# A change to a kernel

A Trainium2 kernel in raw Bass. Each change is traced through the code before it is run; then its result is given, and at the end why.

## The inputs

From the reference program:

~~~python
kernel_name = 'mk_prb_d1_jaxref_r4_3da668'
~~~

The reference program's inputs, by name, type and shape:

~~~text
L0_attn_x: float32 [4, 1024, 256]
L0_attn_gamma: float32 [256]
L0_attn_W_qkv: float32 [256, 3072]
L0_attn_W_gates: float32 [256, 16]
L0_attn_b_gates: float32 [16]
L0_attn_W_out: float32 [1024, 256]
L0_ffn_wqkv: float32 [2, 256, 1536]
L0_ffn_q_scale: float32 [2, 64]
L0_ffn_k_scale: float32 [2, 64]
L0_ffn_wo: float32 [2, 512, 256]
L0_ffn_ln_g: float32 [2, 256]
L0_ffn_ln_b: float32 [2, 256]
L0_ffn_w1: float32 [2, 256, 1364]
L0_ffn_b1: float32 [2, 1364]
L0_ffn_w2: float32 [2, 682, 256]
L0_ffn_b2: float32 [2, 256]
~~~

## The kernel

This version passes the check below. Parts that the changes do not touch are left out, as marked.

~~~python
from contextlib import ExitStack
import numpy as np
from concourse import mybir
F32 = mybir.dt.float32
F32R = mybir.dt.float32r
ALU = mybir.AluOpType
ACT = mybir.ActivationFunctionType
AXIS = mybir.AxisListType
P = 128
D = 256
CT = D // P
DH = 64
SEQ = 1024
BATCH = 4
TILES = 4
CHUNK = TILES * P
HALVES = SEQ // CHUNK
CHUNKS = BATCH * HALVES
PAIRS = 4
GROUP = 2 * PAIRS
GC = GROUP * DH
UNITS = 2 * PAIRS
HI, LO = 0, 1
# ... lines 24 to 26 left out
A_HEADS, A_WINDOW = 16, 64
A_GROUPS = A_HEADS // GROUP
# ... lines 29 to 36 left out
class Count:
    def __init__(self, sem, before, steps, sizes, unit=1, credit=0):
        self.sem, self.unit, self.credit = sem, unit, credit
        self.first0, self.before = numbered(before, sizes)
# ... lines 41 to 54 left out
def attention_phase(nc, x, gamma, w_qkv, w_gates, b_gates, w_out, masks, identity, normed, hidden, attended):
    with ExitStack() as ctx:
        def sb(name, shape, dt=F32):
            return ctx.enter_context(nc.sbuf_tensor("a_" + name, shape, dt))
        BLOCKS = HALVES * A_GROUPS
        NU = BLOCKS * UNITS
        NP = BLOCKS * PAIRS
        K0 = P - A_WINDOW
# ... lines 63 to 65 left out
        wgate = sb("wgate", [P, 2, CT, A_HEADS], F32R)
# ... lines 67 to 71 left out
        minus_half = sb("minus_half", [P, TILES])
# ... lines 73 to 80 left out
        prob = sb("prob", [P, 2, 2, 2, 2 * P])
        y_tok = sb("y_tok", [P, TILES, D])
# ... lines 83 to 89 left out
        gate = sb("gate", [P, HALVES, TILES, A_HEADS])
        row_max = sb("row_max", [P, 2, 2, 2])
        neg_max = sb("neg_max", [P, 2, 2, 2])
# ... lines 93 to 99 stand in the diff
        prepare = {2: "load_x", 4: "norm_stats", 5: "norm_apply", 6: "rms_sum", 7: "rms_scale", 9: "rms_apply",
                   13: "transpose_x", 15: "gates"}
        steps = []
        for s in range(NU + 3):
            k, r = divmod(s, UNITS)
            if s < NU:
                steps.append(("scores", s))
# ... lines 107 to 122 left out
            if r % 2 == 1 and k < A_GROUPS:
                steps.append(("keep_keys", s // 2))
            if r % 2 == 1 and A_GROUPS - 1 <= k < BLOCKS - 1:
                steps.append(("keys_back", PAIRS * (k + 1) + r // 2))
            if r == 2 and k < BLOCKS:
                steps.append(("project_v", k))
            for h in range(HALVES):
# ... lines 130 to 136 stand in the diff
        highs = {kind: n for kind, n in fills.items() if kind not in ("project_out", "gates")}
        filled = count("filled", fills)
        hi_taken = count("hi_taken", highs)
# ... lines 140 to 159 left out
        rms_ready = count("rms_ready", {"rms_scale": 1})
        x_ready = count("x_ready", {"rms_apply": 1})
        gate_biased = count("gate_biased", {"gates": 1})
        gate_exped = count("gate_exped", {"gates": 1})
        gate_plus_1 = count("gate_plus_1", {"gates": 1})
        gated = count("gated", {"gates": 1})
        keys_kept = count("keys_kept", {"keep_keys": 1}, unit=16, credit=1)
        keys_back = count("keys_back", {"keys_back": 1}, unit=16, credit=1)
# ... lines 168 to 174 stand in the diff
        zero_rows_ready = nc.alloc_semaphore("a_zero_rows_ready")
        zero_rows_stored = nc.alloc_semaphore("a_zero_rows_stored")
# ... lines 177 to 195 stand in the diff
            return (k // A_GROUPS) % HALVES, k % A_GROUPS
        def unit_place(u):
            return u // UNITS, u % UNITS // 2, 2 * (u % 2)
        def values_of(half, group, tile):
            return v_kept[:, group] if tile < 0 or (half == 0 and tile == TILES - 1) else v[:, tile]
        def value_operand(half, group, tile, part, pair, head):
            return values_of(half, group, tile)[:, part, pair, head:head + 2, :].rearrange("p b d -> p (b d)")
# ... lines 203 to 208 left out
        def _(sp):
            sp.dma_start(ident[:], identity).then_inc(consts_loaded, 16)
            sp.dma_start(mask[:], masks.rearrange("s p k -> p s k")[:, :, K0:2 * P]).then_inc(consts_loaded, 16)
            sp.dma_start(gamma_row[:], gamma.unsqueeze(0).broadcast_to([P, D])).then_inc(consts_loaded, 16)
            sp.dma_start(bgate_row[:], b_gates.unsqueeze(0).broadcast_to([P, A_HEADS])).then_inc(consts_loaded, 16)
            for each in (y_stored, keys_kept, keys_back):
                sp.sem_inc(each.sem, 1)
            def load_x(it, h):
                if it is not None:
                    sp.wait_ge(filled.sem, filled.past(it, ("transpose_x", h - 1), CT - 1) if h else filled.upto(it, -1))
                sequence, half = prepared(it, h)
                sp.dma_start(x_tok[:], tokens_of(x, sequence, half)).then_inc(x_loaded.sem, 16)
            def store_normed(it, h):
                sp.wait_ge(x_normed.sem, x_normed.past(it, ("norm_apply", h)))
                sequence, half = prepared(it, h)
# ... lines 224 to 236 stand in the diff
                    if kind == "load_x":
                        load_x(it, a)
                    elif kind == "norm_apply":
                        store_normed(it, a)
                    elif kind == "load_y":
                        sp.wait_ge(y_stored.sem, y_stored.upto(it, a - 1))
                        sp.sem_inc(sp_carried, 1)
                        sp.dma_start(y_tok[:], tokens_of(x, it, a)).then_inc(y_loaded.sem, 16)
                    elif kind == "keep_keys":
                        sp.wait_ge(emptied.sem, emptied.past(it, ("project_qk", a), 1) if a >= PAIRS else emptied.upto(it, -1))
# ... lines 247 to 250 left out
                    elif kind == "keys_back":
                        k, pair = divmod(a, PAIRS)
                        sp.wait_ge(scored.sem, scored.past(it, ("scores", UNITS * (k - 1) + 2 * pair + 1)))
                        sp.wait_ge(keys_back.sem, keys_back.upto(it, keys_back.number(it, step) - 1))
                        sp.dma_start(kT[:, :, pair, 0:A_WINDOW].bitcast(F32), k_kept[:, k % A_GROUPS, :, pair, :].bitcast(F32)).then_inc(keys_back.sem, 16)
                    elif kind == "project_out" and a % A_GROUPS == A_GROUPS - 1:
                        sp.wait_ge(emptied.sem, emptied.past(it, step, TILES - 1))
                        sp.dma_start(tokens_of(attended, it, a // A_GROUPS), y_tok[:]).then_inc(y_stored.sem, 16)
            sp.wait_ge(y_stored.sem, y_stored.upto(BATCH, -1))
            sp.wait_ge(normed_stored.sem, normed_stored.upto(BATCH, -1))
            sp.wait_ge(zero_rows_stored, 16 * 2)
        @block.gpsimd
        def _(pool):
            pool.memset(zero_rows[:], 0.0).then_inc(zero_rows_ready, 1)
            pool.memset(minus_half[:], -0.5)
            pool.memset(kT[:, :, :, 0:A_WINDOW].bitcast(F32), 0.0)
            for t in range(TILES):
                for part in (HI, LO):
                    pool.memset(v[:, t, part, :, ZERO, :].bitcast(F32), 0.0)
            for group in range(A_GROUPS):
                for part in (HI, LO):
                    pool.memset(v_kept[:, group, part, :, ZERO, :].bitcast(F32), 0.0)
            pool.wait_ge(stage_emptied, len(pieces))
            pool.memset(prob[:, :, :, :, 0:K0], 0.0).then_inc(zeroed, 1)
            def power(it, h):
                pool.wait_ge(var_ready.sem, var_ready.past(it, ("norm_stats", h)))
                nc.gpsimd.tensor_tensor(rstd[:], rstd[:], minus_half[:], ALU.pow).then_inc(rstd_ready.sem, 1)
            def rms_power(it, h):
                pool.wait_ge(ms_ready.sem, ms_ready.past(it, ("rms_scale", h)))
                nc.gpsimd.tensor_tensor(rms[:], rms[:], minus_half[:], ALU.pow).then_inc(rms_ready.sem, 1)
            pool.wait_ge(zeroed, 1)
            power(None, HALVES - 1)
            rms_power(None, HALVES - 1)
            with pool.Fori(0, BATCH) as it:
                for kind, a in steps:
                    if kind == "norm_stats":
                        power(it, a)
                    elif kind == "rms_scale":
                        rms_power(it, a)
                    elif kind == "weigh":
                        for head in (0, 1):
                            pool.wait_ge(weighed.sem, weighed.past(it, (kind, a), head))
                            part = prob[:, a % 2, head, :, K0:2 * P]
# ... lines 294 to 296 left out
        def _(pe):
# ... lines 298 to 306 left out
            def transpose_x(it, h):
                pe.wait_ge(x_ready.sem, x_ready.past(it, ("rms_apply", h)))
# ... lines 309 to 313 left out
            def gates(it, h):
                pe.wait_ge(emptied.sem, emptied.past(it, ("transpose_x", h), CT - 1))
                out = take_bank(it, filled.number(it, ("gates", h)))
                for t in range(TILES):
                    last = products(out[:, t * A_HEADS:(t + 1) * A_HEADS], lambda c, part: xT[:, part, c, t * P:(t + 1) * P],
                                    lambda c, part: wgate[:, part, c, :], CT)
                last.then_inc(filled.sem, 1)
            def project_qk(it, a):
                k, pair = divmod(a, PAIRS)
                _, group = half_group(k)
                if k % A_GROUPS == 0 and pair == 0:
                    pe.wait_ge(emptied.sem, emptied.past(it, ("transpose_x", k // A_GROUPS - 1), CT - 1))
                for which in (0, 1):
                    out = take_bank(it, filled.number(it, ("project_qk", a), which))
                    col = which * A_INNER + (group * PAIRS + pair) * P
                    products(out[:], lambda c, part: wqkv[:, part, c, col:col + P], lambda c, part: xT[:, part, c, :],
# ... lines 330 to 339 stand in the diff
                    if kind == "project_qk":
                        project_qk(it, a)
                    elif kind == "scores":
                        k, pair, tile = unit_place(a)
                        half, group = half_group(k)
                        if tile == 0:
                            pe.wait_ge(emptied.sem, emptied.past(it, ("project_qk", PAIRS * k + pair), 1) if k else emptied.upto(it, -1))
                            if half:
                                pe.wait_ge(keys_back.sem, keys_back.past(it, ("keys_back", PAIRS * k + pair)))
# ... lines 349 to 365 left out
                    elif kind == "values":
                        k, pair = divmod(a, PAIRS)
# ... lines 368 to 376 left out
                    elif kind == "project_v":
                        _, group = half_group(a)
                        for t in range(TILES):
                            out = take_bank(it, filled.number(it, (kind, a), t))
                            col = 2 * A_INNER + group * GC
                            products(out[:], lambda c, part: xT[:, part, c, t * P:(t + 1) * P], lambda c, part: wqkv[:, part, c, col:col + GC],
                                     CT).then_inc(filled.sem, 1)
                    elif kind == "project_out":
                        _, group = half_group(a)
                        pe.wait_ge(o_emptied.sem, o_emptied.past(it, ("values", PAIRS * (a + 1) - 1)))
# ... lines 387 to 394 left out
        def high_targets(it, kind, a):
            if kind == "project_qk":
                k, pair = divmod(a, PAIRS)
                _, group = half_group(k)
                return [lambda part: q_o[:, group, part, pair, :], lambda part: kT[:, part, pair, A_WINDOW:A_WINDOW + CHUNK]]
            if kind == "project_v":
# ... lines 401 to 404 left out
            assert kind == "transpose_x"
            return [(lambda part, c=c: xT[:, part, c, :]) for c in range(CT)]
# ... lines 407 to 415 stand in the diff
                    act.wait_ge(filled.sem, filled.upto(it, n))
                    nc.scalar.activation(place(HI), like(bank[n % 3], place(HI)), ACT.Copy).then_inc(hi_taken.sem, 1)
            def rms_sum(it, h):
                act.wait_ge(x_normed.sem, x_normed.past(it, ("norm_apply", h)))
                for t in range(TILES):
                    if it is not None or t:
                        act.wait_ge(squared.sem, squared.upto(it, squared.number(it, ("rms_sum", h), t) - 1))
                    nc.scalar.activation(square[:], x_tok[:, t, :], ACT.Square, accum_out=sumsq[:, t:t + 1]).then_inc(squared.sem, 1)
# ... lines 424 to 434 stand in the diff
                        act.wait_ge(keys_kept.sem, keys_kept.past(it, ("keep_keys", a - PAIRS)))
                    if kind in highs:
                        take_high(it, kind, a)
# ... lines 438 to 445 left out
                    elif kind == "values":
                        _, group = half_group(a // PAIRS)
                        act.wait_ge(o_filled.sem, o_filled.past(it, (kind, a)))
                        nc.scalar.activation(q_o[:, group, HI, a % PAIRS, :], o_bank[:], ACT.Copy).then_inc(o_hi_taken.sem, 1)
                    elif kind == "rms_sum":
                        rms_sum(it, a)
                    elif kind == "gates":
                        gates(it, a)
# ... lines 454 to 462 stand in the diff
                    dve.wait_ge(hi_taken.sem, hi_taken.past(it, (kind, a), i))
                    nc.vector.tensor_tensor(place(LO), like(bank[n % 3], place(LO)), place(HI).bitcast(F32), ALU.subtract).then_inc(emptied.sem, 1)
            def norm_stats(it, h):
                dve.wait_ge(x_loaded.sem, x_loaded.past(it, ("load_x", h)))
                for t in range(TILES):
                    last = nc.vector.bn_stats(bn[:, t, :], x_tok[:, t, :])
                last.then_inc(bn_done.sem, 1)
                dve.wait_ge(bn_done.sem, bn_done.past(it, ("norm_stats", h)))
                dve.sem_inc(dve_carried, 1)
                for t in range(TILES):
                    last = nc.vector.bn_aggr(mean_var[:, t, :], bn[:, t, :])
                last.then_inc(aggregated.sem, 1)
                dve.wait_ge(aggregated.sem, aggregated.past(it, ("norm_stats", h)))
                nc.vector.tensor_scalar(rstd[:], mean_var[:, :, 1], 1e-5, None, ALU.add).then_inc(var_ready.sem, 1)
            def norm_apply(it, h):
                dve.wait_ge(rstd_ready.sem, rstd_ready.past(it, ("norm_stats", h)))
                for t in range(TILES):
                    last = nc.vector.tensor_scalar(x_tok[:, t, :], x_tok[:, t, :], mean_var[:, t, 0:1], rstd[:, t:t + 1], ALU.subtract, ALU.mult)
                last.then_inc(x_normed.sem, 1)
            def rms_scale(it, h):
                dve.wait_ge(squared.sem, squared.past(it, ("rms_sum", h), TILES - 1))
                nc.vector.tensor_scalar(rms[:], sumsq[:], 1e-24, 1.0 / D, ALU.max, ALU.mult).then_inc(ms_ready.sem, 1)
            def rms_apply(it, h):
                dve.wait_ge(rms_ready.sem, rms_ready.past(it, ("rms_scale", h)))
                dve.wait_ge(normed_stored.sem, normed_stored.past(it, ("norm_apply", h)))
                for t in range(TILES):
                    last = nc.vector.scalar_tensor_tensor(out=x_tok[:, t, :], in0=x_tok[:, t, :], scalar=rms[:, t:t + 1], in1=gamma_row[:],
                                                          op0=ALU.mult, op1=ALU.mult)
                last.then_inc(x_ready.sem, 1)
            def gates(it, h):
                n = filled.number(it, ("gates", h))
                dve.wait_ge(filled.sem, filled.upto(it, n))
                logits = bank[n % 3][:, 0:TILES * A_HEADS].rearrange("p (t h) -> p t h", t=TILES)
                g = nc.vector.tensor_tensor(gate_in[:], logits, bgate_row[:].unsqueeze(1).broadcast_to([P, TILES, A_HEADS]), ALU.add)
                g.then_inc(gate_biased.sem, 1)
                dve.wait_ge(gate_exped.sem, gate_exped.past(it, ("gates", h)))
                nc.vector.tensor_scalar(gate_in[:], gate_in[:], 1.0, None, ALU.add).then_inc(gate_plus_1.sem, 1)
# ... lines 500 to 514 stand in the diff
                        k, _, tile = unit_place(a)
                        half, _ = half_group(k)
                        dve.wait_ge(scored.sem, scored.past(it, (kind, a)))
                        dve.sem_inc(dve_carried, 1)
                        for head in (0, 1):
                            for t in (0, 1):
                                s = scores[a % 2][head][:, t, K0:2 * P]
# ... lines 522 to 529 left out
                    elif kind == "weigh":
                        k, pair, tile = unit_place(a)
# ... lines 532 to 534 left out
                        for head in (0, 1):
# ... lines 536 to 538 left out
                            nc.vector.tensor_tensor(weight[:, a % 2, head], row_inv[:, a % 2, head],
                                                    gate[:, half, tile:tile + 2, group * GROUP + 2 * pair + head], ALU.mult).then_inc(weighed.sem, 1)
                    elif kind == "values":
                        _, group = half_group(a // PAIRS)
                        dve.wait_ge(o_hi_taken.sem, o_hi_taken.past(it, (kind, a)))
                        nc.vector.tensor_tensor(q_o[:, group, LO, a % PAIRS, :], o_bank[:], q_o[:, group, HI, a % PAIRS, :].bitcast(F32),
                                                ALU.subtract).then_inc(o_emptied.sem, 1)
                    elif kind == "project_out":
# ... lines 547 to 549 left out
                        for t in range(TILES):
                            n = filled.number(it, (kind, a), t)
                            dve.wait_ge(filled.sem, filled.upto(it, n))
                            nc.vector.tensor_tensor(y_tok[:, t, :], bank[n % 3][:, 0:D], y_tok[:, t, :], ALU.add).then_inc(emptied.sem, 1)
# ... lines 554 to 563 left out
F_HEADS, F_WINDOW, F_DEPTH = 8, 128, 2
F_INNER = F_HEADS * DH
HID = D * 4 * 2 // 3
FH = 6
# ... lines 568 to 571 left out
def ffn_phase(nc, layer, state_in, state_out, ahead_out, attended, wqkv_in, q_scale, k_scale, wo_in, ln_g, ln_b, w1_in, b1, w2_in, b2,
              masks, identity, tables_in):
    with ExitStack() as ctx:
        def sb(name, shape, dt=F32):
# ... lines 576 to 589 left out
        minus_half = sb("minus_half", [P, 2 * F_HEADS])
        x_tok = sb("x_tok", [P, TILES, D])
        x1 = sb("x1", [P, TILES, D])
# ... lines 593 to 598 left out
        prob = sb("prob", [P, 2, 2, 2, 2 * P])
# ... lines 600 to 606 left out
        mean_var = sb("mean_var", [P, TILES, 2])
        rstd = sb("rstd", [P, TILES])
        row_max = sb("row_max", [P, 2, 2, 2])
# ... lines 610 to 616 stand in the diff
        o_bank = ctx.enter_context(nc.psum_tensor(f"f{layer}_o_bank", [P, CHUNK], F32))
        y_banks = scores[1]
        steps = []
        for h in range(HALVES):
            u0, p0, t0, j0 = h * UNITS, h * PAIRS, h * TILES, h * FH
            early = {0: [("load_x", h), ("load_tables", h)], 1: [("scale_tables", h)], 2: [("transpose_x", h)], 4: [("load_x1", h)],
                     5: [("rope", t0)], 7: [("rope_sum", t0), ("rope", t0 + 1)]}
# ... lines 624 to 633 left out
            steps += [("project_qk", t0 + 2), ("values", p0 + 2), ("transpose", u0 + 6), ("rope_sum", t0 + 1), ("rope", t0 + 2),
# ... lines 635 to 637 left out
                      ("up", j0), ("rope_sum", t0 + 3)]
            for j in range(1, FH):
                steps.append(("up", j0 + j))
                if j == FH - 1:
                    steps.append(("transpose_qk", t0 + 3))
                steps.append(("down", j0 + j - 1))
                if j == 3 and attended is not None:
# ... lines 645 to 656 stand in the diff
            return Count(sem(name), before, steps, sizes, unit, credit)
        fills = {"project_qk": 2, "project_v": TILES, "project_o": TILES, "transpose": 2, "transpose_x": CT, "transpose_h": CT,
                 "transpose_qk": 2, "up": 2}
        highs = {kind: n for kind, n in fills.items() if kind not in ("project_qk", "project_o", "up")}
        filled = count("filled", fills)
        hi_taken = count("hi_taken", highs)
# ... lines 663 to 698 left out
        downed = count("downed", {"down": 1})
        x2_ready = count("x2_ready", {"out": 2}, credit=1)
        x2_stored = count("x2_stored", {"out": 1}, unit=16, credit=1)
# ... lines 702 to 708 stand in the diff
        zeroed = sem("zeroed")
        pieces = []
        for c in range(CT):
            rows = slice(c * P, (c + 1) * P)
            for c0, c1 in ((0, 2 * F_INNER), (2 * F_INNER, 3 * F_INNER)):
                pieces.append((wqkv_in[rows, c0:c1], wqkv[:, HI, c, c0:c1], wqkv[:, LO, c, c0:c1]))
        pieces.append((wo_in.rearrange("(c p) n -> p c n", p=P), wo[:, HI], wo[:, LO]))
        for c in range(CT):
            rows = slice(c * P, (c + 1) * P)
            for c0, c1 in ((0, HID), (HID, 2 * HID)):
                pieces.append((w1_in[rows, c0:c1], w1[:, HI, c, c0:c1], w1[:, LO, c, c0:c1]))
        for j0, j1, m in ((0, 4, HT), (4, FH - 1, HT), (FH - 1, FH, HL)):
            r0 = j0 * HT
            pieces.append((w2_in[r0:r0 + (j1 - j0) * m, :].rearrange("(j p) n -> p j n", p=m), w2[0:m, HI, j0:j1, :], w2[0:m, LO, j0:j1, :]))
# ... lines 723 to 730 stand in the diff
            return v_kept[:] if tile < 0 or (half == 0 and tile == TILES - 1) else v[:, tile]
        def value_operand(half, tile, part, pair, head):
            return values_of(half, tile)[:, part, pair, head:head + 2, :].rearrange("p b d -> p (b d)")
        def like(source, place):
            if len(place.shape) == 2:
                return source[:]
            if len(place.shape) == 3:
# ... lines 738 to 757 left out
        CONSTS, SCALES = 8, 6
        block = ctx.enter_context(nc.Block())
        @block.sync
        def _(sp):
            sp.sem_inc(x2_stored.sem, 1)
            sp.sem_inc(attended_added.sem, 1)
            def load_x(it, h):
                if it is not None:
                    if attended is None or h == 0:
                        sp.wait_ge(filled.sem, filled.past(it, ("transpose_h", h - 1), CT - 1) if h else filled.upto(it, -1))
# ... lines 768 to 772 left out
            def load_tables(it, h):
                if it is not None:
                    sp.wait_ge(roped.sem, roped.upto(it, h * TILES - 1))
                sp.dma_start(tables[:], tables_in[(h + 1) % HALVES]).then_inc(tables_loaded.sem, 16)
            load_x(None, HALVES - 1)
# ... lines 778 to 786 stand in the diff
                row = row.unsqueeze(0).broadcast_to([P, DH])
                sp.dma_start(scale_rows[:, which, COS, :], row).then_inc(scales_loaded, 16)
                sp.dma_start(scale_rows[:, which, SIN, 0:DH // 2], row[:, DH // 2:DH]).then_inc(scales_loaded, 16)
                sp.dma_start(scale_rows[:, which, SIN, DH // 2:DH], row[:, 0:DH // 2]).then_inc(scales_loaded, 16)
            sp.dma_start(mask[:], masks.rearrange("s p k -> p s k")).then_inc(consts_loaded, 16)
            for row, place in ((ln_g, ln_g_row), (ln_b, ln_b_row), (b2, b2_row)):
                sp.dma_start(place[:], row.unsqueeze(0).broadcast_to([P, D])).then_inc(consts_loaded, 16)
            for which in (0, 1):
                c0, c1 = which * HID, which * HID + (FH - 1) * HT
                sp.dma_start(b1_cols[0:HT, which, 0:FH - 1], b1[c0:c1].rearrange("(j p) -> p j", p=HT), allow_slow_non_contiguous=True).then_inc(consts_loaded, 16)
                sp.dma_start(b1_cols[0:HL, which, FH - 1:FH], b1[c1:c0 + HID].rearrange("(j p) -> p j", p=HL), allow_slow_non_contiguous=True).then_inc(consts_loaded, 16)
# ... lines 798 to 803 stand in the diff
                        load_x(it, a)
                    elif kind == "load_tables":
                        load_tables(it, a)
                    elif kind == "load_x1":
                        sp.wait_ge(x2_stored.sem, x2_stored.upto(it, a - 1))
                        sp.sem_inc(sp_carried, 1)
                        sp.dma_start(x1[:], tokens_of(state_in, it, a, ahead=1)).then_inc(x1_loaded.sem, 16)
# ... lines 811 to 813 left out
                    elif kind == "shift":
                        sp.wait_ge(emptied.sem, emptied.past(it, ("project_o", a), TILES - 1))
                        sp.dma_start(x_tok[1:P, :, P:D], x1[0:P - 1, :, P:D]).then_inc(shifted.sem, 16)
                        sp.dma_start(x_tok[0:1, 1:TILES, P:D], x1[P - 1:P, 0:TILES - 1, P:D]).then_inc(shifted.sem, 16)
# ... lines 818 to 820 left out
                        if a == 0:
                            sp.dma_start(edge[:, 1, :], x1[P - 1:P, TILES - 1, P:D]).then_inc(edge_kept.sem, 16)
                    elif kind == "add_attended":
                        sp.wait_ge(filled.sem, filled.past(it, ("transpose_h", a), CT - 1))
                        sp.dma_start(x_tok[:], tokens_of(attended, it, a)).then_inc(attended_loaded.sem, 16)
                    elif kind == "out":
                        sp.wait_ge(x2_ready.sem, x2_ready.past(it, (kind, a), 1))
                        sp.dma_start(tokens_of(state_out, it, a, ahead=ahead_out), x1[:]).then_inc(x2_stored.sem, 16)
            sp.wait_ge(x2_stored.sem, x2_stored.upto(BATCH, -1))
        @block.gpsimd
        def _(pool):
# ... lines 832 to 839 left out
            last.then_inc(zeroed, 1)
            pool.wait_ge(zeroed, 1)
            def scale_tables(it, h):
                pool.wait_ge(tables_loaded.sem, tables_loaded.past(it, ("load_tables", h)))
# ... lines 844 to 847 left out
            def norms(it, a):
                pool.wait_ge(clamped.sem, clamped.past(it, ("project_qk", a)))
                n = norm[:, a % TILES].rearrange("p i h -> p (i h)")
                nc.gpsimd.tensor_tensor(n, n, minus_half[:], ALU.pow).then_inc(norm_ready.sem, 1)
            def rope(it, a):
                pool.wait_ge(sin_ready.sem, sin_ready.past(it, ("rope", a)))
# ... lines 854 to 865 left out
            pool.wait_ge(consts_loaded, 16 * CONSTS)
            with pool.Fori(0, BATCH) as it:
                for kind, a in steps:
# ... lines 869 to 880 left out
                    elif kind == "ln_stats":
                        pool.wait_ge(var_ready.sem, var_ready.past(it, (kind, a)))
                        nc.gpsimd.tensor_tensor(rstd[:], rstd[:], minus_half[:, 0:TILES], ALU.pow).then_inc(rstd_ready.sem, 1)
                    elif kind == "x1_bias":
# ... lines 885 to 887 left out
                        nc.gpsimd.tensor_tensor(x1[:], x1[:], b2_row[:].unsqueeze(1).broadcast_to([P, TILES, D]), ALU.add).then_inc(x1_biased.sem, 1)
                    elif kind == "add_attended":
                        pool.wait_ge(attended_loaded.sem, attended_loaded.past(it, (kind, a)))
                        pool.wait_ge(x1_biased.sem, x1_biased.past(it, ("x1_bias", a)))
                        nc.gpsimd.tensor_tensor(x1[:], x1[:], x_tok[:], ALU.add).then_inc(attended_added.sem, 1)
        @block.tensor
        def _(pe):
# ... lines 895 to 909 left out
            def prepare(it, kind, a):
                if kind == "transpose_x":
                    pe.wait_ge(x_loaded.sem, x_loaded.past(it, ("load_x", a)))
                    transpose_tok(it, kind, a, x_tok)
                elif kind == "project_qk":
                    if a % TILES == 0:
                        pe.wait_ge(emptied.sem, emptied.past(it, ("transpose_x", a // TILES), CT - 1))
                    for which in (QUERY, KEY):
                        out = take_bank(it, filled.number(it, (kind, a), which))
                        t = a % TILES
                        products(out[:], lambda c, part: actT[:, part, c, t * P:(t + 1) * P],
                                 lambda c, part: wqkv[:, part, c, which * F_INNER:(which + 1) * F_INNER], CT).then_inc(filled.sem, 1)
                elif kind == "project_v":
                    for t in range(TILES):
                        out = take_bank(it, filled.number(it, (kind, a), t))
                        products(out[:], lambda c, part: actT[:, part, c, t * P:(t + 1) * P],
                                 lambda c, part: wqkv[:, part, c, 2 * F_INNER:3 * F_INNER], CT).then_inc(filled.sem, 1)
                elif kind == "transpose_qk":
                    pe.wait_ge(roped.sem, roped.past(it, ("rope_sum", a)))
# ... lines 929 to 934 left out
            for kind, a in before:
                if kind == "project_qk" and a % TILES == 0:
                    pe.wait_ge(stage_emptied, 4)
                prepare(None, kind, a)
            pe.wait_ge(stage_emptied, len(pieces))
            pe.wait_ge(zeroed, 1)
            with pe.Fori(0, BATCH) as it:
                for kind, a in steps:
                    prepare(it, kind, a)
                    if kind == "scores":
                        half, s = divmod(a, UNITS)
                        pair, tile = s // 2, 2 * (s % 2)
# ... lines 947 to 969 left out
                    elif kind == "values":
                        half, pair = divmod(a, PAIRS)
# ... lines 972 to 979 left out
                    elif kind == "project_o":
                        pe.wait_ge(o_emptied.sem, o_emptied.past(it, ("values", PAIRS * (a + 1) - 1)))
# ... lines 982 to 988 left out
                    elif kind == "up":
                        j, m = hidden_of(a)
                        if j == 0:
                            pe.wait_ge(emptied.sem, emptied.past(it, ("transpose_h", a // FH), CT - 1))
                        for i, c0 in enumerate((HID, 0)):
                            out = take_bank(it, filled.number(it, (kind, a), i))
                            col = c0 + j * HT
                            products(out[0:m, :], lambda c, part: w1[:, part, c, col:col + m], lambda c, part: actT[:, part, c, :],
                                     CT).then_inc(filled.sem, 1)
# ... lines 998 to 1009 left out
        def _(act):
            act.sem_inc(exped.sem, 1)
            def take_high(it, kind, a):
                for i, place in enumerate(places_of(kind, a)):
                    n = filled.number(it, (kind, a), i)
                    act.wait_ge(filled.sem, filled.upto(it, n))
                    nc.scalar.activation(place(HI), like(bank[n % 3], place(HI)), ACT.Copy).then_inc(hi_taken.sem, 1)
            def take_raw(it, a):
# ... lines 1018 to 1022 left out
                for which in (QUERY, KEY):
                    act.wait_ge(filled.sem, filled.upto(it, first + which))
                    nc.scalar.activation(qk_tok[:, a % TILES, which, :], bank[(first + which) % 3][:], ACT.Copy)
                    if ("project_qk", a - 1) in (emptied.first0 if it is None else emptied.first):
                        act.wait_ge(emptied.sem, emptied.past(it, ("project_qk", a - 1), which))
                    elif it is not None:
                        act.wait_ge(emptied.sem, emptied.upto(it, -1))
# ... lines 1030 to 1036 stand in the diff
                elif kind == "project_qk":
                    take_raw(None, a)
            with act.Fori(0, BATCH) as it:
                for kind, a in steps:
                    if kind == "transpose_qk" and a == TILES - 1:
                        act.wait_ge(keys_shifted.sem, keys_shifted.past(it, ("shift_keys", 0)))
                    if kind in highs:
# ... lines 1044 to 1053 left out
                    elif kind == "values":
                        act.wait_ge(o_filled.sem, o_filled.past(it, (kind, a)))
                        nc.scalar.activation(q_o[:, HI, a % PAIRS, :], o_bank[:], ACT.Copy).then_inc(o_hi_taken.sem, 1)
                    elif kind == "up":
# ... lines 1058 to 1066 left out
                        nc.scalar.activation(u[0:m, a % 4, HI, :], gu[0:m, a % 2, :], ACT.Copy).then_inc(u_hi.sem, 1)
        @block.vector
        def _(dve):
            dve.sem_inc(o_emptied.sem, 1)
            dve.sem_inc(x2_ready.sem, 1)
            def take_low(it, kind, a):
                for i, place in enumerate(places_of(kind, a)):
                    n = filled.number(it, (kind, a), i)
                    dve.wait_ge(hi_taken.sem, hi_taken.past(it, (kind, a), i))
                    nc.vector.tensor_tensor(place(LO), like(bank[n % 3], place(LO)), place(HI).bitcast(F32), ALU.subtract).then_inc(emptied.sem, 1)
            def sum_squares(it, a):
                for which in (QUERY, KEY):
                    dve.wait_ge(raw_taken.sem, raw_taken.past(it, ("project_qk", a), which))
                    nc.vector.tensor_reduce(norm[:, a % TILES, which, :], square[:, which, :].rearrange("p (h d) -> p h d", d=DH), AXIS.X,
                                            ALU.add).then_inc(emptied.sem, 1)
                dve.wait_ge(emptied.sem, emptied.past(it, ("project_qk", a), KEY))
                nc.vector.tensor_scalar(norm[:, a % TILES], norm[:, a % TILES], 1e-24, None, ALU.max).then_inc(clamped.sem, 1)
            def rope(it, a):
                if a % TILES == 0:
                    dve.wait_ge(tables_ready.sem, tables_ready.past(it, ("scale_tables", a // TILES)))
# ... lines 1087 to 1090 left out
            def rope_sum(it, a):
                place = qk_tok[:, a % TILES]
                dve.wait_ge(cos_ready.sem, cos_ready.past(it, ("rope", a)))
                nc.vector.tensor_tensor(place, place, sin_part[:], ALU.add).then_inc(rope_added.sem, 1)
                dve.wait_ge(norm_ready.sem, norm_ready.past(it, ("project_qk", a)))
                dve.wait_ge(rope_added.sem, rope_added.past(it, ("rope_sum", a)))
                nc.vector.tensor_tensor(by_head(place), by_head(place), norm[:, a % TILES].unsqueeze(3).broadcast_to([P, 2, F_HEADS, DH]),
                                        ALU.mult).then_inc(roped.sem, 1)
            for kind, a in before:
                if kind == "split":
                    _, hi, lo = pieces[a]
                    dve.wait_ge(stage_hi_taken, a + 1)
                    nc.vector.tensor_tensor(lo, stage_of(a), hi.bitcast(F32), ALU.subtract).then_inc(stage_emptied, 1)
# ... lines 1104 to 1111 left out
            dve.wait_ge(consts_loaded, 16 * CONSTS)
            with dve.Fori(0, BATCH) as it:
                for kind, a in steps:
# ... lines 1115 to 1134 left out
                    elif kind == "values":
                        dve.wait_ge(o_hi_taken.sem, o_hi_taken.past(it, (kind, a)))
                        nc.vector.tensor_tensor(q_o[:, LO, a % PAIRS, :], o_bank[:], q_o[:, HI, a % PAIRS, :].bitcast(F32),
                                                ALU.subtract).then_inc(o_emptied.sem, 1)
# ... lines 1139 to 1144 left out
                    elif kind == "project_o":
                        dve.wait_ge(x1_loaded.sem, x1_loaded.past(it, ("load_x1", a)))
                        for t in range(TILES):
                            n = filled.number(it, (kind, a), t)
                            dve.wait_ge(filled.sem, filled.upto(it, n))
                            nc.vector.tensor_tensor(x1[:, t, :], bank[n % 3][:, 0:D], x1[:, t, :], ALU.add).then_inc(emptied.sem, 1)
# ... lines 1151 to 1176 left out
                    elif kind == "up":
# ... lines 1178 to 1184 left out
                        nc.vector.tensor_tensor(u[0:m, a % 4, LO, :], gu[0:m, a % 2, :], u[0:m, a % 4, HI, :].bitcast(F32),
                                                ALU.subtract).then_inc(u_ready.sem, 1)
# ... lines 1187 to 1238 left out
~~~

## The check

Each version is built for the chip and then run in the instruction-level simulator with its race detector on. The run must end, and the outputs must be finite and agree with the reference within bounds. A version can fail by a data race, a semaphore race, a deadlock, NaN or inf, wrong values, a read of memory that it has not written, or a refusal by the build. The simulator fills memory that was never written with NaN and refuses most reads of bytes that still belong to an earlier tile.

## Change 1, to the kernel above

~~~diff
--- before.py
+++ after.py
@@ -93,7 +93,8 @@
         row_sum = sb("row_sum", [P, 2, 2, 2])
         row_inv = sb("row_inv", [P, 2, 2, 2])
         weight = sb("weight", [P, 2, 2, 2])
-        stage = prob[:].rearrange("p a b c d -> p (a b c d)").rearrange("p (s n) -> p s n", s=2)
+        halves = prob[:].rearrange("p a b c d -> p (a b c d)").rearrange("p (s n) -> p s n", s=2)
+        stages = [halves[:, 0], halves[:, 1], y_tok[:].rearrange("p t d -> p (t d)")]
         scores = [[ctx.enter_context(nc.psum_tensor(f"a_scores{i}{h}", [P, 2, 2 * P], F32)) for h in (0, 1)] for i in (0, 1)]
         bank = [ctx.enter_context(nc.psum_tensor(f"a_bank{i}", [P, 512], F32)) for i in range(3)]
         o_bank = ctx.enter_context(nc.psum_tensor("a_o_bank", [P, CHUNK], F32))
@@ -130,7 +131,10 @@
                 if s - 2 * UNITS * h in prepare:
                     steps.append((prepare[s - 2 * UNITS * h], h))
         steps += [("project_qk", PAIRS * BLOCKS + 3), ("project_out", BLOCKS - 1)]
-        before = [(kind, HALVES - 1) for kind in prepare.values()] + [("project_qk", PAIRS * BLOCKS + i) for i in range(PAIRS)]
+        e, a0 = HALVES - 1, PAIRS * BLOCKS
+        before = [("load_x", e), ("norm_stats", e), ("norm_apply", e), ("rms_sum", e), ("rms_scale", e), ("split", 0), ("rms_apply", e),
+                  ("split", 1), ("transpose_x", e), ("split", 2), ("split", 3), ("split", 4), ("gates", e), ("project_qk", a0), ("split", 5),
+                  ("project_qk", a0 + 1), ("split", 6), ("project_qk", a0 + 2), ("split", 7), ("project_qk", a0 + 3), ("split", 8)]
         def count(name, sizes, unit=1, credit=0):
             return Count(nc.alloc_semaphore("a_" + name), before, steps, sizes, unit, credit)
         fills = {"project_qk": 2, "project_v": TILES, "project_out": TILES, "transpose": 2, "transpose_x": CT, "gates": 1}
@@ -168,7 +172,7 @@
         y_loaded = count("y_loaded", {"load_y": 1}, unit=16)
         y_stored = count("y_stored", {"load_y": 1}, unit=16, credit=1)
         consts_loaded = nc.alloc_semaphore("a_consts_loaded")
-        staged = [nc.alloc_semaphore(f"a_staged{i}") for i in (0, 1)]
+        staged = [nc.alloc_semaphore(f"a_staged{i}") for i in range(3)]
         stage_hi_taken = nc.alloc_semaphore("a_stage_hi_taken")
         stage_emptied = nc.alloc_semaphore("a_stage_emptied")
         dve_carried, sp_carried = nc.alloc_semaphore("a_dve_carried"), nc.alloc_semaphore("a_sp_carried")
@@ -177,19 +181,19 @@
         zeroed = nc.alloc_semaphore("a_zeroed")
         CONSTS = 4
         pieces = []
-        for c in range(CT):
-            for n in range(3):
+        pieces.append((w_gates.rearrange("(c p) n -> p c n", p=P), wgate[:, HI], wgate[:, LO]))
+        for n in range(3):
+            for c in range(CT):
                 cols = slice(n * A_INNER, (n + 1) * A_INNER)
                 pieces.append((w_qkv[c * P:(c + 1) * P, cols], wqkv[:, HI, c, cols], wqkv[:, LO, c, cols]))
         wo_rows = w_out.rearrange("(c p) n -> p c n", p=P)
         for c in range(0, A_INNER // P, 4):
             pieces.append((wo_rows[:, c:c + 4, :], wout[:, HI, c:c + 4, :], wout[:, LO, c:c + 4, :]))
-        pieces.append((w_gates.rearrange("(c p) n -> p c n", p=P), wgate[:, HI], wgate[:, LO]))
         def stage_of(i):
             shape = pieces[i][1].shape
             if len(shape) == 2:
-                return stage[:, i % 2, 0:shape[1]]
-            return stage[:, i % 2, 0:shape[1] * shape[2]].rearrange("p (c n) -> p c n", n=shape[2])
+                return stages[i % 3][:, 0:shape[1]]
+            return stages[i % 3][:, 0:shape[1] * shape[2]].rearrange("p (c n) -> p c n", n=shape[2])
         def prepared(it, h):
             return 0 if it is None else (it + (h + 1) // HALVES) % BATCH, (h + 1) % HALVES
         def half_group(k):
@@ -224,13 +228,15 @@
                 sp.dma_start(tokens_of(normed, sequence, half, ahead=1), x_tok[:]).then_inc(normed_stored.sem, 16)
             load_x(None, HALVES - 1)
             for i, (src, _, _) in enumerate(pieces):
-                if i >= 2:
-                    sp.wait_ge(stage_emptied, i - 1)
-                sp.dma_start(stage_of(i), src).then_inc(staged[i % 2], 16)
+                if i == 3:
+                    store_normed(None, HALVES - 1)
+                if i >= 3:
+                    sp.wait_ge(stage_emptied, i - 2)
+                sp.dma_start(stage_of(i), src).then_inc(staged[i % 3], 16)
             sp.wait_ge(zero_rows_ready, 1)
             for state in (normed, hidden):
                 sp.dma_start(state[:, 0, :], zero_rows[:]).then_inc(zero_rows_stored, 16)
-            store_normed(None, HALVES - 1)
+            sp.wait_ge(stage_emptied, len(pieces))
             with sp.Fori(0, BATCH) as it:
                 for step in steps:
                     kind, a = step
@@ -330,10 +336,11 @@
                              CT).then_inc(filled.sem, 1)
             pe.wait_ge(consts_loaded, 16 * CONSTS)
             transpose_x(None, HALVES - 1)
-            pe.wait_ge(stage_emptied, len(pieces))
+            pe.wait_ge(stage_emptied, 5)
             gates(None, HALVES - 1)
             for pair in range(PAIRS):
                 project_qk(None, PAIRS * BLOCKS + pair)
+            pe.wait_ge(stage_emptied, len(pieces))
             pe.wait_ge(zeroed, 1)
             with pe.Fori(0, BATCH) as it:
                 for kind, a in steps:
@@ -407,9 +414,6 @@
         @block.scalar
         def _(act):
             act.sem_inc(exped.sem, 1)
-            for i, (_, hi, _) in enumerate(pieces):
-                act.wait_ge(staged[i % 2], 16 * (i // 2 + 1))
-                nc.scalar.activation(hi, stage_of(i), ACT.Copy).then_inc(stage_hi_taken, 1)
             def take_high(it, kind, a):
                 for i, place in enumerate(high_targets(it, kind, a)):
                     n = filled.number(it, (kind, a), i)
@@ -424,11 +428,16 @@
             def gates(it, h):
                 act.wait_ge(gate_biased.sem, gate_biased.past(it, ("gates", h)))
                 nc.scalar.activation(gate_in[:], gate_in[:], ACT.Exp, scale=-1.0).then_inc(gate_exped.sem, 1)
-            rms_sum(None, HALVES - 1)
-            take_high(None, "transpose_x", HALVES - 1)
-            gates(None, HALVES - 1)
-            for pair in range(PAIRS):
-                take_high(None, "project_qk", PAIRS * BLOCKS + pair)
+            for kind, a in before:
+                if kind == "split":
+                    act.wait_ge(staged[a % 3], 16 * (a // 3 + 1))
+                    nc.scalar.activation(pieces[a][1], stage_of(a), ACT.Copy).then_inc(stage_hi_taken, 1)
+                elif kind == "rms_sum":
+                    rms_sum(None, a)
+                elif kind == "gates":
+                    gates(None, a)
+                elif kind in highs:
+                    take_high(None, kind, a)
             with act.Fori(0, BATCH) as it:
                 for kind, a in steps:
                     if kind == "project_qk" and PAIRS <= a < PAIRS * (A_GROUPS + 1):
@@ -454,9 +463,6 @@
         @block.vector
         def _(dve):
             dve.sem_inc(o_emptied.sem, 1)
-            for i, (_, hi, lo) in enumerate(pieces):
-                dve.wait_ge(stage_hi_taken, i + 1)
-                nc.vector.tensor_tensor(lo, stage_of(i), hi.bitcast(F32), ALU.subtract).then_inc(stage_emptied, 1)
             def take_low(it, kind, a):
                 for i, place in enumerate(high_targets(it, kind, a)):
                     n = filled.number(it, (kind, a), i)
@@ -500,15 +506,19 @@
                 dve.wait_ge(gate_plus_1.sem, gate_plus_1.past(it, ("gates", h)))
                 nc.vector.reciprocal(gate[:, (h + 1) % HALVES], gate_in[:]).then_inc(gated.sem, 1)
                 dve.sem_inc(emptied.sem, 1)
-            norm_stats(None, HALVES - 1)
-            norm_apply(None, HALVES - 1)
-            rms_scale(None, HALVES - 1)
-            dve.wait_ge(consts_loaded, 16 * CONSTS)
-            rms_apply(None, HALVES - 1)
-            take_low(None, "transpose_x", HALVES - 1)
-            gates(None, HALVES - 1)
-            for pair in range(PAIRS):
-                take_low(None, "project_qk", PAIRS * BLOCKS + pair)
+            prepare_steps = {"norm_stats": norm_stats, "norm_apply": norm_apply, "rms_scale": rms_scale, "rms_apply": rms_apply, "gates": gates}
+            for kind, a in before:
+                if kind == "split":
+                    _, hi, lo = pieces[a]
+                    dve.wait_ge(stage_hi_taken, a + 1)
+                    nc.vector.tensor_tensor(lo, stage_of(a), hi.bitcast(F32), ALU.subtract).then_inc(stage_emptied, 1)
+                elif kind == "rms_apply":
+                    dve.wait_ge(consts_loaded, 16 * CONSTS)
+                    rms_apply(None, a)
+                elif kind in prepare_steps:
+                    prepare_steps[kind](None, a)
+                elif kind in highs:
+                    take_low(None, kind, a)
             with dve.Fori(0, BATCH) as it:
                 for kind, a in steps:
                     if kind == "scores":
@@ -610,7 +620,8 @@
         neg_max = sb("neg_max", [P, 2, 2, 2])
         row_sum = sb("row_sum", [P, 2, 2, 2])
         weight = sb("weight", [P, 2, 2, 2])
-        stage = prob[:].rearrange("p a b c d -> p (a b c d)").rearrange("p (s n) -> p s n", s=2)
+        halves = prob[:].rearrange("p a b c d -> p (a b c d)").rearrange("p (s n) -> p s n", s=2)
+        stages = [halves[:, 0], halves[:, 1], x1[:].rearrange("p t d -> p (t d)")]
         u = probT[:].rearrange("p a b c -> p (a b c)").rearrange("p (s a n) -> p s a n", s=4, a=2)
         scores = [[ctx.enter_context(nc.psum_tensor(f"f{layer}_scores{i}{h}", [P, 2, 2 * P], F32)) for h in (0, 1)] for i in (0, 1)]
         bank = [ctx.enter_context(nc.psum_tensor(f"f{layer}_bank{i}", [P, 512], F32)) for i in range(3)]
@@ -645,12 +656,12 @@
                     steps.append(("add_attended", h))
             steps += [("down", j0 + FH - 1), ("out", h)]
         e, t0 = HALVES - 1, (HALVES - 1) * TILES
-        before = [("load_x", e), ("load_tables", e), ("scale_tables", e), ("split", 0), ("split", 1), ("transpose_x", e), ("split", 2),
-                  ("split", 3)]
-        for t in range(TILES):
-            before += [("project_qk", t0 + t), ("split", 4 + 2 * t), ("rope", t0 + t), ("split", 5 + 2 * t), ("rope_sum", t0 + t),
-                       ("transpose_qk", t0 + t)]
-        before.append(("project_v", e))
+        before = [("load_x", e), ("load_tables", e), ("split", 0), ("transpose_x", e), ("split", 1), ("split", 2), ("split", 3),
+                  ("scale_tables", e), ("project_qk", t0), ("project_qk", t0 + 1), ("rope", t0), ("split", 4), ("project_qk", t0 + 2),
+                  ("rope_sum", t0), ("rope", t0 + 1), ("split", 5), ("project_qk", t0 + 3), ("rope_sum", t0 + 1), ("rope", t0 + 2),
+                  ("split", 6), ("transpose_qk", t0), ("project_v", e), ("rope_sum", t0 + 2), ("rope", t0 + 3), ("split", 7),
+                  ("transpose_qk", t0 + 1), ("rope_sum", t0 + 3), ("split", 8), ("transpose_qk", t0 + 2), ("split", 9),
+                  ("transpose_qk", t0 + 3), ("split", 10), ("split", 11)]
         def sem(name):
             return nc.alloc_semaphore(f"f{layer}_{name}")
         def count(name, sizes, unit=1, credit=0):
@@ -702,7 +713,7 @@
         ident_loaded = sem("ident_loaded")
         scales_loaded = sem("scales_loaded")
         consts_loaded = sem("consts_loaded")
-        staged = [sem(f"staged{i}") for i in (0, 1)]
+        staged = [sem(f"staged{i}") for i in range(3)]
         stage_hi_taken = sem("stage_hi_taken")
         stage_emptied = sem("stage_emptied")
         dve_carried, sp_carried = sem("dve_carried"), sem("sp_carried")
@@ -723,8 +734,8 @@
         def stage_of(i):
             shape = pieces[i][1].shape
             if len(shape) == 2:
-                return stage[:, i % 2, 0:shape[1]]
-            return stage[0:shape[0], i % 2, 0:shape[1] * shape[2]].rearrange("p (c n) -> p c n", n=shape[2])
+                return stages[i % 3][:, 0:shape[1]]
+            return stages[i % 3][0:shape[0], 0:shape[1] * shape[2]].rearrange("p (c n) -> p c n", n=shape[2])
         def prepared(it, h):
             return 0 if it is None else (it + (h + 1) // HALVES) % BATCH, (h + 1) % HALVES
         def values_of(half, tile):
@@ -778,9 +789,9 @@
             sp.dma_start(ident[:], identity).then_inc(ident_loaded, 16)
             load_tables(None, HALVES - 1)
             def stage_piece(i):
-                if i >= 2:
-                    sp.wait_ge(stage_emptied, i - 1)
-                sp.dma_start(stage_of(i), pieces[i][0]).then_inc(staged[i % 2], 16)
+                if i >= 3:
+                    sp.wait_ge(stage_emptied, i - 2)
+                sp.dma_start(stage_of(i), pieces[i][0]).then_inc(staged[i % 3], 16)
             for i in range(4):
                 stage_piece(i)
             for which, row in ((QUERY, q_scale), (KEY, k_scale)):
@@ -798,6 +809,7 @@
             for i in range(4, len(pieces)):
                 stage_piece(i)
             sp.wait_ge(zeroed, 1)
+            sp.wait_ge(stage_emptied, len(pieces))
             with sp.Fori(0, BATCH) as it:
                 for kind, a in steps:
                     if kind == "load_x":
@@ -1030,7 +1042,7 @@
                     nc.scalar.activation(square[:, which, :], bank[(first + which) % 3][:], ACT.Square).then_inc(raw_taken.sem, 1)
             for kind, a in before:
                 if kind == "split":
-                    act.wait_ge(staged[a % 2], 16 * (a // 2 + 1))
+                    act.wait_ge(staged[a % 3], 16 * (a // 3 + 1))
                     nc.scalar.activation(pieces[a][1], stage_of(a), ACT.Copy).then_inc(stage_hi_taken, 1)
                 elif kind in highs:
                     take_high(None, kind, a)
~~~

### Trace

1. The hunks, in order.
 - Attention buffers: `stage` becomes `stages`, two halves of `prob` plus `y_tok`.
 - `before` becomes a hand-written list with `split` steps.
 - `staged` grows to three semaphores.
 - `pieces` is reordered, with the gate weights first; `stage_of` uses `i % 3`.
 - SP: three pieces are issued before any `stage_emptied` wait, `store_normed` moves to i == 3, and a wait for all pieces is added before the loop.
 - PE: `gates` waits for 5 splits, and the full wait moves behind the `project_qk` preparations.
 - ACT and DVE: the leading split loops go, and both walk `before`.
 - FFN: `stages` with `x1`, a new `before`, three `staged`, `stage_of`, `stage_piece`, an added SP wait, and ACT's `a % 3`.
 - No hunk touches the gpsimd block of the attention phase.

2. Piece counts and sizes. Attention has 1 gate piece, 3 * 2 = 6 of `w_qkv`, and range(0, 8, 4) = 2 of `w_out`, so 9. The splits are 0..8, also 9. `prob` holds 2*2*2*256 = 2048 fp32 per partition, so a half is 1024. `y_tok` is 4*256 = 1024. The widest pieces are 1024 columns and 4*256 = 1024; the gate piece is 2*16 = 32. All fit. No SBUF tensor is added, so no space sum is needed.

3. FFN counts. There are 4 (`wqkv`) + 1 (`wo`) + 4 (`w1`) + 3 (`w2`) = 12, and the splits are 0..11. Widths are 1024, 512, 1024, 682 or less, and 1024/256/256, within the 1024 of `x1`. `stages[i % 3][0:shape[0], ...]` keeps the partition cut for `w2`.

4. Slot reuse in attention. Piece 3 lands in slot 0 after `sp.wait_ge(stage_emptied, 1)`, meaning split 0 has been finished by DVE. Piece 8 lands in slot 2 after `stage_emptied` >= 6, meaning piece 5 is finished. ACT waits `staged[a % 3]` for 16 * (a // 3 + 1): piece 0 waits 16, piece 4 waits 32 on `staged[1]`, and piece 8 waits 48 on `staged[2]`. Each slot has one DMA in flight, because the next one waits for DVE's completion of the previous piece, which itself followed ACT. The Trainium skill's DMA page warns that two in-flight DMAs sharing a semaphore can satisfy a wait early; here that cannot occur.

5. Is `y_tok` or `x1` overwritten while staging? The first `load_y` sits in SP's loop, behind the added `sp.wait_ge(stage_emptied, len(pieces))`. `load_x1` in the FFN sits behind the same added wait. Both are ordered after the last reader.

6. PE thresholds. `gates` needs piece 0. `project_qk` for block PAIRS * BLOCKS has `half_group(k)` with group 0, and reads the Q and K columns, whose pieces are n = 0 and 1, so indices 1..4. `stage_emptied` >= 5 covers pieces 0..4. `w_qkv`'s V columns and `wout` are covered by the later full wait.

7. What precedes the first split on DVE? The list now begins `load_x, norm_stats, norm_apply, rms_sum, rms_scale, split 0`. DVE runs `norm_stats(None, 1)`: it waits `x_loaded`, does bn_stats and bn_aggr, then the add that increments `var_ready`. It then runs `norm_apply(None, 1)`, whose first line is `dve.wait_ge(rstd_ready.sem, rstd_ready.past(it, ("norm_stats", h)))`. Who increments `rstd_ready`? Only Pool does, in `power`: `nc.gpsimd.tensor_tensor(rstd[:], ...pow).then_inc(rstd_ready.sem, 1)`.

8. Pool's order, read line by line:
 - memsets of `zero_rows`, `minus_half`, `kT`, `v` and `v_kept`;
 - then `pool.wait_ge(stage_emptied, len(pieces))`, that is, >= 9;
 - then the memset of `prob` into `zeroed`, then `pool.wait_ge(zeroed, 1)`;
 - only then `power(None, HALVES - 1)`.

 So the first `rstd_ready` increment comes after `stage_emptied` reaches 9.

9. Who raises `stage_emptied`? Only the DVE subtract in the `split` branch, `.then_inc(stage_emptied, 1)`. The removed loop ran it nine times before `norm_stats`, so Pool's wait was met first. Now split 0 stands behind `norm_apply` in DVE's stream. DVE waits for `rstd_ready`, Pool waits for `stage_emptied` >= 9, and `stage_emptied` is 0. The two wait on each other.

10. Could a credit free it? The definition of `rstd_ready` is in left-out lines. A credit here is paid by an explicit `sem_inc` on the consumed counter, as with `y_stored`, `keys_kept`, `exped` and `o_emptied`. No such line for `rstd_ready` appears in the printed starts of SP, Pool, ACT or DVE, and `past` for the first real production must exceed any credit, or the norm would read an unfinished power. Even if DVE slipped past, `rms_scale` precedes split 0 and follows `rms_sum`; `rms_apply` after split 0 needs `rms_ready`, which is Pool's `rms_power`, also behind the 9-piece wait. By then at most one split has been done, so Pool would still be stuck.

11. State of the others at the stall. ACT's first preparation is `rms_sum`, waiting for `x_normed`, which DVE never produces; its split 0 lies behind that. SP has issued `load_x` and pieces 0, 1 and 2, then waits in `store_normed` for `x_normed` at i == 3. PE waits in `transpose_x` for `x_ready`. No engine can move `stage_emptied`. The stall does not depend on timing.

12. Does an earlier race come before it? Until the stall only the constants, `x_tok` and three distinct stage slots are written by DMA, Pool memsets disjoint buffers, and DVE reads `x_tok` after its load. `bn_stats` to `bn_aggr` is covered by the `bn_done` wait, and `bn_aggr` to the add by `aggregated`. Nothing conflicting is seen.

13. FFN remainder. The Pool lines holding its early memsets are left out. The printed `zeroed` wait precedes its preparation work, and whether it waits for all pieces is not printed. The attention fault does not need it.

14. Weighing. The cycle between DVE's `rstd_ready` wait and Pool's `stage_emptied` >= 9 wait is certain on every schedule and lies in the prologue of the attention phase. The shapes, slot reuse and PE thresholds close. The forecast is a hang there, before any output could be compared.

Verdict before the run: it deadlocks (chance of passing: 3 in 100).

### Result

The version deadlocked.

~~~text
DeadlockException: Deadlock detected!
simulate(): machine quiescent with 42 timeline(s) still parked — deadlock:
  core 0 I-275: parked on SemWait { wait: SyncWait { sync_type: semaphore, id: 137, ant_name: Some("a_stage_emptied"), wait_mode: sem_ge_imm, wait_value: Some(9), wait_reg: None }, receive_overhead_ns: 35 }
  core 0 I-3036: parked on SemWait { wait: SyncWait { sync_type: semaphore, id: 118, ant_name: Some("a_x_normed"), wait_mode: sem_ge_imm, wait_value: Some(1), wait_reg: None }, receive_overhead_ns: 8 }
[cut]
~~~

## Trying a fix

Steps 7 to 9 found it: I-275 is Pool's wait for `a_stage_emptied` at 9, and I-3036 is one of the `a_x_normed` waits at 1 behind `norm_apply`. Both powers must precede the nine-piece wait, with `minus_half` ordered by another semaphore than `zeroed`.

~~~diff
--- before.py
+++ after.py
@@ -268,6 +268,6 @@
         @block.gpsimd
         def _(pool):
-            pool.memset(zero_rows[:], 0.0).then_inc(zero_rows_ready, 1)
-            pool.memset(minus_half[:], -0.5)
+            pool.memset(zero_rows[:], 0.0)
+            pool.memset(minus_half[:], -0.5).then_inc(zero_rows_ready, 1)
             pool.memset(kT[:, :, :, 0:A_WINDOW].bitcast(F32), 0.0)
             for t in range(TILES):
@@ -277,6 +277,5 @@
                 for part in (HI, LO):
                     pool.memset(v_kept[:, group, part, :, ZERO, :].bitcast(F32), 0.0)
-            pool.wait_ge(stage_emptied, len(pieces))
-            pool.memset(prob[:, :, :, :, 0:K0], 0.0).then_inc(zeroed, 1)
+            pool.wait_ge(zero_rows_ready, 1)
             def power(it, h):
                 pool.wait_ge(var_ready.sem, var_ready.past(it, ("norm_stats", h)))
@@ -285,7 +284,9 @@
                 pool.wait_ge(ms_ready.sem, ms_ready.past(it, ("rms_scale", h)))
                 nc.gpsimd.tensor_tensor(rms[:], rms[:], minus_half[:], ALU.pow).then_inc(rms_ready.sem, 1)
-            pool.wait_ge(zeroed, 1)
             power(None, HALVES - 1)
             rms_power(None, HALVES - 1)
+            pool.wait_ge(stage_emptied, len(pieces))
+            pool.memset(prob[:, :, :, :, 0:K0], 0.0).then_inc(zeroed, 1)
+            pool.wait_ge(zeroed, 1)
             with pool.Fori(0, BATCH) as it:
                 for kind, a in steps:
~~~

Both powers now need only DVE's own outputs and `minus_half`, so DVE can reach all nine splits. The `prob` memset still follows the last stage read, and `zeroed` still follows the `kT` and `v` memsets. `zero_rows_ready` keeps its count of 1, but now relies on Pool completing `zero_rows` before `minus_half`. The main risk is a second fault in the FFN order, whose Pool lines are partly left out. Chance of passing: 83 in 100.

The patched version passed the check.

The run confirms that nothing after the removed cycle fails the check, the FFN order included; the patched version was not run on a chip. The patch cures the fault and keeps the interleaved splits. `zero_rows_ready` now also stands for the `minus_half` memset, which SP's earlier wait for `x_normed` in `store_normed` already implies, so SP's store of `zero_rows` is not held longer. Putting all splits ahead of `norm_stats` in `before` would undo the interleaving and, alone, would still deadlock: SP waits in `store_normed` for `x_normed` before it issues piece 3, and DVE would raise `x_normed` only after all nine splits.

## Why change 1 failed

The deciding rule comes from the code: a wait must not precede, on its own engine, work that the incrementing engine needs first. In the passing kernel DVE ran every split before `norm_stats`, so Pool's same wait was met first. A chip would hang too, since the Trainium skill's page on debugging hangs names unsatisfiable semaphore waits as a cause (not run).

The trace in hindsight. The forecast was right. Steps 7 to 9 decided it, and step 11's account of SP and ACT waiting for `x_normed` fits the message.

Step 10 rested partly on left-out lines, the definition of `rstd_ready` and the body of `Count`; the deadlock settles that no credit frees DVE. Step 13 left the FFN Pool lines open; the patched version does not touch them, so no second fault there fails the check. What steps 2 to 6 accept in piece counts, slots and PE thresholds also stands in the patched version.

To carry over. When weight splitting is interleaved with preparation steps on some engines, check each engine, those left unchanged included, for a wait on the split count that stands before work that any of the counted splits now depends on. If such a wait is moved, check what else it ordered, as `zeroed` did for `minus_half`.
